# A change to a kernel

A Trainium2 kernel in raw Bass for eight cores. Each change is traced through the code before it is run; then its result is given, and at the end why.

## The inputs

From the reference program:

~~~python
kernel_name = 'mk_adaln_d1_jaxref_1024_b7b79e'
def setup_inputs(seed: int = 0):
    np.random.seed(seed)
    _w = jnp.asarray
    def _L0_attn_setup():
        import jax, jax.numpy as jnp
        import numpy as np
        HID = 1024
        HEADS = 16
        HEAD_DIM = HID // HEADS
        key = jax.random.key(seed)
        ks = jax.random.split(key, 6)
        N, S = (4, 4096)
        scale = 1.0 / np.sqrt(HID)
        return {'x': jax.random.normal(ks[0], (N, S, HID), dtype=jnp.float32), 'Wq': jax.random.normal(ks[1], (HID, HID), dtype=jnp.float32) * scale, 'Wk': jax.random.normal(ks[2], (HID, HID), dtype=jnp.float32) * scale, 'Wv': jax.random.normal(ks[3], (HID, HID), dtype=jnp.float32) * scale, 'Wo': jax.random.normal(ks[4], (HID, HID), dtype=jnp.float32) * scale, 'bo': jnp.zeros((HID,), dtype=jnp.float32)}
    _L0_attn_in = _L0_attn_setup()
    def _L0_ffn_setup():
        import jax, jax.numpy as jnp
        import numpy as np
        B, S, D, E, K = (4, 2048, 1024, 8, 2)
        EPS, W_THRES, TEMP = (0.0001, 0.1, 1.0)
        key = jax.random.key(seed)
        k1, k2, k3, k4, k5 = jax.random.split(key, 5)
        x = jax.random.normal(k1, (B, S, D), dtype=jnp.float32)
        gate_W = jax.random.normal(k2, (D, E), dtype=jnp.float32) * 0.02
        gate_b = jnp.zeros((E,), dtype=jnp.float32)
        expert_W = jax.random.normal(k3, (E, D, D), dtype=jnp.float32) * 0.02
        expert_b = jnp.zeros((E, D), dtype=jnp.float32)
        return {'x': x, 'gate_W': gate_W, 'gate_b': gate_b, 'expert_W': expert_W, 'expert_b': expert_b}
    _L0_ffn_in = _L0_ffn_setup()
    _L0_c = _w((lambda *s: np.random.randn(*s).astype(np.float32) * 0.05)(16, 1024))
    _L0_wmod = _w((lambda *s: np.random.randn(*s).astype(np.float32) * 0.05)(1024, 6 * 1024) * (1024 ** -0.5))
    _d = {
        "L0_attn_x": _L0_attn_in["x"],
        "L0_attn_Wq": _L0_attn_in["Wq"],
        "L0_attn_Wk": _L0_attn_in["Wk"],
        "L0_attn_Wv": _L0_attn_in["Wv"],
        "L0_attn_Wo": _L0_attn_in["Wo"],
        "L0_attn_bo": _L0_attn_in["bo"],
        "L0_ffn_gate_W": _L0_ffn_in["gate_W"],
        "L0_ffn_gate_b": _L0_ffn_in["gate_b"],
        "L0_ffn_expert_W": _L0_ffn_in["expert_W"],
        "L0_ffn_expert_b": _L0_ffn_in["expert_b"],
        "L0_c": _L0_c,
        "L0_wmod": _L0_wmod,
    }
    _x0 = _d["L0_attn_x"]
    _d["L0_attn_x"] = jax.random.normal(jax.random.fold_in(jax.random.key(seed), 1), (16, 2048, 1024), dtype=_x0.dtype)
    del _x0
    return _d
~~~

## The kernel

This version passes the check below. Parts that the changes do not touch are left out, as marked.

~~~python
import numpy as np
import concourse.bass as bass
import concourse.mybir as mybir
from concourse.bass_utils import run_bass_kernel_spmd
F32 = mybir.dt.float32
BF16 = mybir.dt.bfloat16
I32 = mybir.dt.int32
U8 = mybir.dt.uint8
AF = mybir.ActivationFunctionType
ALU = mybir.AluOpType
AX = mybir.AxisListType
HID = 1024
HEADS = 16
HD = 64
NCHUNK = 8
N_SEQ = 2
# ... lines 17 to 20 left out
SEQ = 2048
NT = SEQ // 128
NU = N_SEQ * NT
TRASH = 128
# ... lines 25 to 33 left out
NTH = [sum(1 for m, _ in ORDER[:i + 1] if m == n) for i, (n, _) in enumerate(ORDER)]
NI = len(ORDER)
C_TRI, C_M, C_J, C_J128, C_IOTA, C_P, C_TOK, C_RST, C_ONE, C_SEL, C_DIAG, C_END = np.cumsum(
    [0, 64, 16, NJ, NJ, 128, 1, NT, NEXP * NT, NEXP, HEADS, 128]).tolist()
LN = 8
X1 = 9
MID = 8
RT_D, RT_M, RT_WT, RT_POS, RT_E, RT_OH, RT = 4, 10, 31, 37, 42, 42, 77
# ... lines 42 to 49 stand in the diff
    nc = bass.Bass("TRN2", target_bir_lowering=False,
                   dynamic_dma_scratch_size=16384)
    def din(name, shape):
        return nc.dram_tensor(name, shape, F32, kind="ExternalInput").ap()
    dx = din("x", [N_SEQ * SEQ, HID])
    dwq = din("wq", [HID, HID])
    dwk = din("wk", [HID, HID])
    dwvt = din("wvt", [HID, HID])
# ... lines 58 to 64 left out
    dwmod = din("wmod", [HID, 6 * HID])
# ... lines 66 to 68 left out
    dout = [nc.dram_tensor(f"out{n}", [TRASH + SEQ, HID], F32, kind="ExternalOutput").ap()
            for n in range(N_SEQ)]
    h2scr = [nc.dram_tensor(f"h2scr{n}", [TRASH + SEQ, HID], BF16).ap() for n in range(N_SEQ)]
    modscr = nc.dram_tensor("modscr", [N_SEQ * 6, HID], BF16).ap()
    def wview(d):
        return d.rearrange("(k p) f -> p k f", p=128)
# ... lines 75 to 77 left out
    def at(name, shape, dtype, off):
        return nc.alloc_sbuf_tensor_at(name, shape, dtype, offset=START + off).ap()
    W16 = 16384
    EXP = at("EXP", [128, NEXP, W16], U8, 0)
    WK = at("WK", [128, NCHUNK, HID], BF16, 0)
    WQ = at("WQ", [128, NCHUNK, HID], BF16, W16)
    WVT = at("WVT", [128, NCHUNK, HID], BF16, 2 * W16)
    WVP = [at("WVP0", [128, NCHUNK, HID], BF16, 3 * W16),
           at("WVP1", [128, NCHUNK, HID], BF16, W16)]
# ... lines 87 to 100 stand in the diff
    ball8 = at("ball8", [NEXP, HID], BF16, SC + 26624)
# ... lines 102 to 107 stand in the diff
    t2 = at("t2", [128, HID], F32, RE + 8192)
# ... lines 109 to 121 stand in the diff
        size = int(np.prod(shape[1:])) * (2 if dtype == BF16 else 4)
        a = at(name, shape, dtype, top)
        top += -(-size // 32) * 32
        return a
    garep = place_at("garep", [128, HID], BF16)
    cb1rep = place_at("cb1rep", [128, HID], BF16)
    sbrep = place_at("sbrep", [128, HID], BF16)
# ... lines 129 to 134 stand in the diff
    gbrep = place_at("gbrep", [128, NEXP], F32)
    ctsb = place_at("ctsb", [128, NCHUNK, N_SEQ], F32)
    csil = place_at("csil", [128, NCHUNK, N_SEQ], BF16)
    lnst = [place_at(f"lnst{i}", [128, 16], F32) for i in range(3)]
    ffst = [place_at(f"ffst{i}", [128, 16], F32) for i in range(2)]
    bd8 = place_at("bd8", [128, 128], BF16)
    att = place_at("att", [16, 128], BF16)
    e16 = place_at("e16", [16, 64], F32)
    idx = [place_at(f"idx{n}", [128, NJ], I32) for n in range(N_SEQ)]
# ... lines 144 to 174 left out
    RTS = [Routing(0, 7 * W16), Routing(1, WO_AT)]
    psA = nc.alloc_psum_tensor("psA", [128, 1024], F32).ap()
    psB = nc.alloc_psum_tensor("psB", [128, 1024], F32).ap()
    psC = nc.alloc_psum_tensor("psC", [128, 1024], F32).ap()
    psT = nc.alloc_psum_tensor("psT", [128, 1024], BF16).ap()
    psG = nc.alloc_psum_tensor("psG", [128, 512], F32).ap()
# ... lines 181 to 186 stand in the diff
    d_id = sem("d_id")
    d_cst = sem("d_cst")
    d_cst2 = sem("d_cst2")
# ... lines 190 to 197 stand in the diff
    d_xb = [sem(f"d_xb{i}") for i in range(3)]
    d_xo = [sem(f"d_xo{i}") for i in range(4)]
# ... lines 200 to 204 left out
    d_gb = [sem(f"d_gb{n}") for n in range(N_SEQ)]
    d_hg = [sem(f"d_hg{i}") for i in range(NHG)]
    d_y = [sem(f"d_y{n}") for n in range(N_SEQ)]
# ... lines 208 to 215 stand in the diff
    t_fd = sem("t_fd")
    t_v = sem("t_v")
# ... lines 218 to 220 left out
    t_wt = sem("t_wt")
    t_tb = sem("t_tb")
# ... lines 223 to 228 stand in the diff
    v_rs = sem("v_rs")
    v_ln = sem("v_ln")
    v_mid = sem("v_mid")
    v_fd = sem("v_fd")
    v_x1 = sem("v_x1")
    v_rt = sem("v_rt")
    v_y = sem("v_y")
    s_sil = sem("s_sil")
# ... lines 237 to 244 stand in the diff
    s_T2 = sem("s_T2")
    s_gx = sem("s_gx")
    s_ht = sem("s_ht")
    def pe(t):
        def mod_first():
            def part(j, n, k, ps):
                for h in range(2):
                    m = t.matmul(halves(ps)[h],
                                 csil[:, k, n:n + 1].to_broadcast([128, 128]),
                                 WMB[j][:, k, 512 * h:512 * h + 512],
                                 start=(k == 0), stop=(k == NCHUNK - 1))
                if k == NCHUNK - 1:
                    m.then_inc(t_md, 1)
            t.wait_ge(s_sil, 1)
            for k in range(NCHUNK):
                t.wait_ge(s_wc, k + 1)
                part(0, 0, k, psA)
                part(0, 1, k, psB)
# ... lines 263 to 337 stand in the diff
            c, h = divmod(v, 2)
            ps = psAB[v % 2] if n == 0 else psC
            if v == 0:
# ... lines 341 to 347 stand in the diff
                t.wait_ge(v_fd, 16)
            else:
                t.wait_ge(s_v, NT + v)
            for k in range(NCHUNK):
                for q in range(2):
                    m = t.matmul(halves(ps)[q], WVP[n][:, k, 128 * c:128 * c + 128],
                                 H1T[n][:, k, 1024 * h + 512 * q:1024 * h + 512 * q + 512],
                                 start=(k == 0), stop=(k == NCHUNK - 1))
            m.then_inc(t_v, 1)
        def output(i):
            n, a = divmod(i, NT)
            ps = psAB[i % 2]
# ... lines 360 to 367 left out
            for m8 in range(NCHUNK):
                for h in range(2):
                    t.matmul(halves(ps)[h], SCR[:, a, m8, :], WO[:, m8, 512 * h:512 * h + 512],
                             start=(m8 == 0), stop=False)
            for h in range(2):
                m = t.matmul(halves(ps)[h], onesb[0:1, :], halves(borow)[h],
                             start=False, stop=True)
            m.then_inc(t_o, 1)
        def turn2(i):
            t.wait_ge(v_x1, X1 * (i + 1))
# ... lines 378 to 384 stand in the diff
            m.then_inc(t_T2, 1)
        def gate(i):
            n, u = divmod(i, NT)
            t.wait_ge(s_T2, i + 1)
            if u == 0:
                if n == 0:
                    t.wait_ge(v_mid, MID + 1)
                else:
                    t.wait_ge(s_v, NU)
# ... lines 394 to 426 left out
        def turn3(i):
            if i >= 2:
                t.wait_ge(s_ht, i - 1)
            elif i == 0:
                t.wait_ge(s_T2, NU)
# ... lines 432 to 436 left out
        def expert(i, pieces):
# ... lines 438 to 445 left out
            if i < 2:
                t.wait_ge(v_x1, X1 * NU)
# ... lines 448 to 450 left out
            for w in range(16):
                k, h = divmod(w, 2)
                t.matmul(halves(y)[h], hgT[i % 3][:, k, :], pieces[w][0],
                         start=(k == 0), stop=False)
                if ev is not None:
                    nxt.append(piece(ev, w))
            for h in range(2):
                m = t.matmul(halves(y)[h], eone[n][0:NEXP, j:j + 1].to_broadcast([NEXP, 128]),
                             halves(ball8)[h], start=False, stop=True)
# ... lines 460 to 493 stand in the diff
            if a < NU:
                output(a)
            if 2 <= a < NT + 2:
                values(1, a - 2)
            if 2 <= a < NU + 2:
# ... lines 499 to 520 left out
    def dve(v):
        def cc(a, n):
            return cst[:, a:a + n]
        def bc(ap, k, shape):
            return ap.unsqueeze(k).to_broadcast(shape)
        def mod_first():
# ... lines 527 to 536 stand in the diff
            v.tensor_scalar_add(ca1rep[1], psA, 1.0).then_inc(v_rep, 1)
# ... lines 538 to 551 stand in the diff
                v.wait_ge(v_rs, b + 1)
                v.scalar_tensor_tensor(mrow[0], mrow[1], 2.0, ps,
                                       ALU.mult, ALU.mult).then_inc(v_rs, 1)
                v.wait_ge(v_rs, b + 2)
                v.tensor_scalar_max(mrow[0], mrow[0], 0.25).then_inc(v_rs, 1)
# ... lines 557 to 564 stand in the diff
            if i >= 3:
                v.wait_ge(v_ln, LN * (i - 2))
            for h in range(2):
                v.bn_stats(c[:, 6 * h:6 * h + 6], halves(x)[h]).then_inc(v_ln, 1)
            v.wait_ge(v_ln, b + 2)
# ... lines 570 to 597 stand in the diff
            v.wait_ge(v_mid, b + 3)
            v.tensor_scalar(e16[:, 32:48], e16[:, 0:16], e16[:, 16:17], None,
                            ALU.subtract).then_inc(v_mid, 1)
            v.wait_ge(s_exp, n + 1)
            v.reduce_sum(e16[:, 17:18], e16[:, 32:48], axis=AX.X).then_inc(v_mid, 1)
            v.wait_ge(v_mid, b + 5)
            v.reciprocal(e16[:, 18:19], e16[:, 17:18]).then_inc(v_mid, 1)
            v.wait_ge(v_mid, b + 6)
            v.tensor_scalar(att.rearrange("p (l b) -> p l b", l=8),
                            bc(e16[:, 32:48], 1, [16, 8, 16]), e16[:, 18:19], None,
                            ALU.mult).then_inc(v_mid, 1)
        def block_diagonal(n):
# ... lines 610 to 622 stand in the diff
            x, c = xo[XO[i]], ffst[i % 2]
            v.wait_ge(t_o, i + 1)
# ... lines 625 to 627 left out
            if i == 0:
                v.wait_ge(t_sel, 2)
            else:
                v.wait_ge(v_x1, b)
            v.tensor_mul(t2, psAB[i % 2], garep).then_inc(v_x1, 1)
# ... lines 633 to 636 left out
            for h in range(2):
                v.bn_stats(c[:, 6 * h:6 * h + 6], halves(x)[h]).then_inc(v_x1, 1)
# ... lines 639 to 642 left out
            v.scalar_tensor_tensor(t2, x, c[:, 12:13], cb1rep,
                                   ALU.subtract, ALU.mult).then_inc(v_x1, 1)
# ... lines 645 to 650 left out
            v.scalar_tensor_tensor(h2b[i % 2], t2, c[:, 15:16], sbrep,
                                   ALU.mult, ALU.add).then_inc(v_x1, 1)
        U8 = [128, NT, NEXP]
        U88 = [128, NT, NEXP, NEXP]
        def choose(n):
# ... lines 656 to 659 left out
            if n == 0:
                v.wait_ge(d_cst2, 4 * 16)
                v.wait_ge(t_v, NU)
            else:
                v.wait_ge(t_o, NU)
# ... lines 665 to 676 left out
            v.tensor_tensor(r.B[1].rearrange("p (u g) -> p u g", u=NT),
                            r.B[1].rearrange("p (u g) -> p u g", u=NT),
                            bc(cc(C_TRI, 64), 1, [128, NT, 64]), ALU.mult).then_inc(v_rt, 1)
# ... lines 680 to 682 left out
            v.reduce_sum(r.K, A4, axis=AX.X).then_inc(v_rt, 1)
# ... lines 684 to 686 left out
            v.reduce_sum(r.m, r.P, axis=AX.X).then_inc(v_rt, 1)
# ... lines 688 to 690 left out
            v.tensor_tensor(r.P, r.P, bc(r.n, 2, U8), ALU.mult).then_inc(v_rt, 1)
# ... lines 692 to 694 left out
            v.tensor_tensor(r.P, r.P, r.M, ALU.mult).then_inc(v_rt, 1)
            v.wait_ge(v_rt, b + 15)
            v.reduce_sum(r.m, r.P, axis=AX.X).then_inc(v_rt, 1)
# ... lines 698 to 700 left out
            v.scalar_tensor_tensor(r.W, r.P, 0.5, bc(r.n, 2, U8),
                                   ALU.mult, ALU.mult).then_inc(v_rt, 1)
# ... lines 703 to 706 left out
            v.tensor_tensor(r.Q2, r.Q, bc(r.W, 1, [128, 2, NT, NEXP]),
                            ALU.mult).then_inc(v_rt, 1)
# ... lines 709 to 711 left out
        def place(n):
# ... lines 713 to 717 left out
            v.tensor_copy(r.T, psG[:, 256:384].rearrange("p (u e) -> p e u", u=NT)).then_inc(v_rt, 1)
            v.wait_ge(v_rt, b + 23)
            v.tensor_tensor_scan(r.I.rearrange("p e u -> p (e u)"), cc(C_RST, 128),
                                 r.T.rearrange("p e u -> p (e u)"), 0.0,
                                 ALU.mult, ALU.add).then_inc(v_rt, 1)
# ... lines 723 to 728 left out
            v.reduce_sum(cnt, r3, axis=AX.X).then_inc(v_rt, 1)
            v.wait_ge(v_rt, b + 27)
            v.tensor_tensor_scan(cum, cc(C_ONE, NEXP), cnt, 0.0, ALU.mult, ALU.add).then_inc(v_rt, 1)
# ... lines 732 to 734 left out
            v.scalar_tensor_tensor(r.I, bc(bas, 2, EM), 128.0, r.T,
                                   ALU.mult, ALU.add).then_inc(v_rt, 1)
# ... lines 737 to 740 left out
            v.tensor_tensor(r.Q2, r.Q, bc(r.R, 1, [128, 2, NT, NEXP]),
                            ALU.mult).then_inc(v_rt, 1)
# ... lines 743 to 749 left out
            v.tensor_scalar_add(r.pos, r.pos, 2.0 ** 23).then_inc(v_rt, 1)
            v.wait_ge(v_rt, b + 35)
            v.tensor_scalar(r.j, r.pos, -2.0 ** 23, 128.0, ALU.add,
                            ALU.mult).then_inc(v_rt, 1)
            v.wait_ge(v_rt, b + 36)
            v.tensor_tensor(r.pos, r.slot, r.j, ALU.subtract).then_inc(v_rt, 1)
            JE = [128, NJ, NEXP]
            je = r.B[0][:, 0:NJ * NEXP].rearrange("p (j e) -> p j e", j=NJ)
            v.tensor_tensor(je, bc(cum, 1, JE), bc(cc(C_J, NJ), 2, JE), ALU.is_le).then_inc(v_rt, 1)
            v.wait_ge(v_rt, b + 38)
            v.reduce_sum(r.E, je, axis=AX.X).then_inc(v_rt, 1)
            v.wait_ge(v_rt, b + 39)
            v.tensor_scalar_min(r.E, r.E, float(NEXP - 1)).then_inc(v_rt, 1)
            v.wait_ge(v_rt, b + 40)
            v.tensor_scalar(eone[n], r.E, cc(C_P, 1), None, ALU.is_equal).then_inc(v_rt, 1)
            v.tensor_scalar(eoff[n], r.E, 0.0, None, ALU.add).then_inc(v_rt, 1)
        def onehot(n, c):
# ... lines 767 to 779 left out
            v.tensor_tensor(rhs[:, :, 0, :], oj, bc(cc(C_TOK + u, 4), 2, AJ),
                            ALU.mult).then_inc(v_rt, 1)
            v.tensor_tensor(rhs[:, :, 1, :], oj, bc(r.wk[:, s], 2, AJ),
                            ALU.mult).then_inc(v_rt, 1)
# ... lines 784 to 786 left out
        def finish(n):
# ... lines 788 to 793 left out
            v.scalar_tensor_tensor(idx[n], r.E, cc(C_P, 1), tab[:, 0:NJ],
                                   ALU.mult, ALU.add).then_inc(v_rt, 1)
            v.tensor_copy(wsl[n], tab[:, NJ:2 * NJ]).then_inc(v_rt, 1)
        def combine(i):
# ... lines 798 to 806 left out
            elif i == 4:
                for k in range(2):
                    v.wait_ge(d_h2w[k], 16 * NT)
            elif i == 5:
                v.wait_ge(t_g, NU)
            v.scalar_tensor_tensor(ysb[i % NYS], psAB[i % 2], wsl[n][:, j:j + 1],
                                   gb2[n], ALU.mult, ALU.mult).then_inc(v_y, 1)
# ... lines 814 to 834 stand in the diff
            out_tile(i)
            if i == 17:
# ... lines 837 to 845 left out
        for i in range(NI):
# ... lines 847 to 852 left out
            elif i == 6:
                finish(1)
    def act(s):
        def mod_first():
            s.wait_ge(d_ct, 16)
            s.activation(csil, ctsb, AF.Silu).then_inc(s_sil, 1)
# ... lines 859 to 864 stand in the diff
            s.activation(c[:, 14:15], c[:, 13:14], AF.Sqrt).then_inc(s_ln, 1)
        def turned(i):
            n, u = divmod(i, NT)
# ... lines 868 to 880 stand in the diff
        def values(n, v):
            c, h = divmod(v, 2)
            ps = psAB[v % 2] if n == 0 else psC
# ... lines 884 to 886 left out
            for po in range(2):
                src = ps[64 * po:64 * po + 64, :].rearrange("p (sg m j) -> p j m sg", m=8, j=2)
# ... lines 889 to 896 left out
        def turned2(i):
# ... lines 898 to 900 left out
            else:
                s.wait_ge(d_modw, 64)
            s.activation(h2T.rearrange("p k t -> p (k t)"), psT, AF.Copy).then_inc(s_T2, 1)
        def gate_exps(n):
            s.wait_ge(v_rt, RT * n + RT_D)
            s.activation(RTS[n].P, RTS[n].P, AF.Exp).then_inc(s_gx, 1)
# ... lines 907 to 921 stand in the diff
                exps(1)
        for a in range(NU + 2):
# ... lines 924 to 927 left out
            if a < NU:
# ... lines 929 to 932 left out
        for i in range(NI):
            s.wait_ge(t_tr, i + 1)
            if i >= 3:
                s.wait_ge(t_y, i - 2)
# ... lines 937 to 948 stand in the diff
        def gather(i):
            n, j = ORDER[i]
# ... lines 951 to 961 left out
        def scatter(i):
# ... lines 963 to 966 left out
                    g.wait_ge(d_x1w[k], 16 * sum(b == k for b in XO[:NT * (n + 1)]))
            if NTH[i] > 1:
# ... lines 969 to 994 stand in the diff
        load_expert(5)
# ... lines 996 to 998 left out
        g.wait_ge(t_v, NU)
# ... lines 1000 to 1017 left out
    def sp(y):
        def ln_load(i):
            if i >= 3:
                y.wait_ge(v_ln, LN * (i - 3) + 5)
            y.dma_start(xb[i % 3], dx[128 * i:128 * i + 128, :]).then_inc(d_xb[i % 3], 16)
# ... lines 1023 to 1027 left out
        def out_load(i):
            b = XO[i]
            if XON[i] > 1:
# ... lines 1031 to 1038 stand in the diff
            y.wait_ge(v_x1, X1 * i + 2)
            y.dma_start(dout[n][r:r + 128, :], xo[XO[i]]).then_inc(d_x1w[XO[i]], 16)
        def h2_store(i):
            n, u = divmod(i, NT)
            r = TRASH + 128 * u
# ... lines 1044 to 1067 stand in the diff
                out_load(i + 3)
            elif XO_LATE <= i + 1 < NU:
                out_load(i + 1)
# ... lines 1071 to 1083 left out
        y.wait_ge(d_z, 64)
# ... lines 1085 to 1111 left out
        Wq.reshape(HID, HEADS, HD).transpose(0, 2, 1).reshape(HID, HID), dtype=f32)
    wk_p = np.ascontiguousarray(
        Wk.reshape(HID, HEADS, HD).transpose(0, 2, 1).reshape(HID, HID), dtype=f32)
    wvt_p = np.ascontiguousarray(
        Wv.T.reshape(HEADS, 8, 8, HID).transpose(1, 2, 0, 3).reshape(HID, HID), dtype=f32)
# ... lines 1117 to 1155 left out
~~~

## The check

Each version is built for the chip and then run in the instruction-level simulator with its race detector on. The run must end, and the outputs must be finite and agree with the reference within bounds. A version can fail by a data race, a semaphore race, a deadlock, NaN or inf, wrong values, a read of memory that it has not written, or a refusal by the build. The simulator fills memory that was never written with NaN and refuses most reads of bytes that still belong to an earlier tile. The race detector takes semaphore waits and drains, with what follows from them, as order. Queue order serves between TensorE's matmuls and transposes, except in the row-tile case below; on another engine it does not order a compute instruction's write after an earlier compute instruction's read, whatever the distance. It also counts as data races, when nothing orders them, two engines on one PSUM bank and 32-partition quadrant, reads included; two matmuls from different row tiles of one tiling mode into one bank and quadrant; and two Pool instructions in which different Q7 cores both read or both write the same 16 partitions, the cores being counted from each operand's start partition. A wait on an engine's compute instruction covers its earlier compute instructions. Most reads of SBUF or PSUM bytes last written under another tensor's name are refused, padding included.

## Change 1, to the kernel above

~~~diff
--- before.py
+++ after.py
@@ -42,8 +42,8 @@
 XO_LATE = 26
 XO = [i % (4 if i < XO_LATE else 2) for i in range(NU)]
 XON = [XO[:i + 1].count(b) for i, b in enumerate(XO)]
-ROW_AT = {8: 2, 13: 3, 19: 4, 22: 5}
-FOLD_AT = 24
+ROW2_AT = 9
+GA, GE = 4, 9
 def halves(ap):
     return ap[:, 0:512], ap[:, 512:1024]
 def build_program():
@@ -87,14 +87,13 @@
     H1T = [at(f"H1T{n}", [128, NCHUNK, SEQ], BF16, (4 + 2 * n) * W16) for n in range(N_SEQ)]
     WM = at("WM", [128, 2, NCHUNK, HID], F32, 4 * W16)
     WMB = [at("WMB0", [128, NCHUNK, HID], BF16, 3 * W16),
-           at("WMB1", [128, NCHUNK, HID], BF16, 2 * W16)]
+           at("WMB1", [128, NCHUNK, HID], BF16, W16)]
     SC = NEXP * W16
     SCR = at("SCR", [128, HEADS, 8, 128], BF16, SC)
-    xb = [at(f"xb{i}", [128, HID], F32, SC + 4096 * i) for i in range(3)]
-    t1 = at("t1", [128, HID], F32, SC + 12288)
-    hb = [at(f"hb{i}", [128, HID], BF16, SC + 16384 + 2048 * i) for i in range(2)]
-    ksb = [at(f"ksb{i}", [128, HID], BF16, SC + 20480 + 2048 * i) for i in range(2)]
-    qsb = [at(f"qsb{i}", [128, HID], BF16, SC + 24576 + 2048 * i) for i in range(2)]
+    HR = at("HR", [128, NT, HID], BF16, SC)
+    WM4 = [at(f"WM4{i}", [128, NCHUNK, HID], BF16, SC + W16 * i) for i in range(2)]
+    xb = [at(f"xb{i}", [128, HID], F32, 2 * W16 + 4096 * i) for i in range(3)]
+    t1 = at("t1", [128, HID], F32, 2 * W16 + 12288)
     hg = [at(f"hg{i}", [128, HID], BF16, SC + 2048 * i) for i in range(NHG)]
     hgT = [at(f"hgT{i}", [128, NCHUNK, 128], BF16, SC + 16384 + 2048 * i) for i in range(3)]
     gb2 = [at(f"gb2{n}", [128, HID], BF16, SC + 22528 + 2048 * n) for n in range(N_SEQ)]
@@ -102,6 +101,7 @@
     ysb = [at("ysb0", [128, HID], F32, SC + 28672)]
     WO_AT = SC + 2 * W16
     WO = at("WO", [128, NCHUNK, HID], BF16, WO_AT)
+    G = at("G", [128, NCHUNK, HID], BF16, WO_AT)
     RE = WO_AT + W16
     xo = ([at(f"xo{i}", [128, HID], F32, RE + 4096 * i) for i in range(2)]
           + [at(f"xo{i}", [128, HID], F32, 8192 + 4096 * (i - 2)) for i in (2, 3)])
@@ -109,13 +109,15 @@
     h2b = [at(f"h2b{i}", [128, HID], BF16, RE + 12288 + 2048 * i) for i in range(2)]
     h2T = at("h2T", [128, NCHUNK, 128], BF16, RE + 16384)
     ysb += [at(f"ysb{i}", [128, HID], F32, RE + 4096 * (i - 1)) for i in range(1, NYS)]
-    esb = at("esb", [128, 128], F32, RE + 8192)
-    mrow = [at(f"mrow{i}", [N_SEQ, HID], F32, RE + 4096 * i) for i in range(2)]
+    sarep = [at(f"sarep{n}", [128, HID], BF16, RE + 2048 * n) for n in range(N_SEQ)]
+    ca1rep = [at(f"ca1rep{n}", [128, HID], BF16, RE + 4096 + 2048 * n) for n in range(N_SEQ)]
+    mrow = [at(f"mrow{i}", [N_SEQ, HID], F32, RE + 8192 + 4096 * i) for i in range(2)]
     mrowb = at("mrowb", [N_SEQ, HID], BF16, RE + 16384)
-    sarep = [at("sarep0", [128, HID], BF16, SC + 28672), at("sarep1", [128, HID], BF16, RE + 12288)]
-    ca1rep = [at("ca1rep0", [128, HID], BF16, SC + 30720), at("ca1rep1", [128, HID], BF16, RE + 14336)]
-    zero = at("zero", [128, HID], F32, RE + 8192)
-    zerob = at("zerob", [128, HID], BF16, RE + 4096)
+    tsb = [at(f"tsb{i}", [128, 512], BF16, RE + 18432 + 1024 * i) for i in range(2)]
+    esb = at("esb", [128, 128], F32, RE + 20480)
+    nid = at("nid", [128, HID], BF16, RE + 22528)
+    zero = at("zero", [128, HID], F32, SC + 16384)
+    zerob = at("zerob", [128, HID], BF16, SC + 20480)
     top = RE + 18432
     def place_at(name, shape, dtype):
         nonlocal top
@@ -129,6 +131,7 @@
     borow = place_at("borow", [1, HID], BF16)
     cst = place_at("consts", [128, C_END], F32)
     id128 = place_at("id128", [128, 128], BF16)
+    idS = place_at("idS", [128, 128], BF16)
     trib = place_at("trib", [128, 128], BF16)
     onesb = place_at("onesb", [128, 128], BF16)
     gatew = place_at("gatew", [128, NCHUNK, NEXP], BF16)
@@ -181,6 +184,23 @@
     psAB = (psA, psB)
     psH = (psT, psC[:, 512:1024].bitcast(BF16))
     psL = (psG[:, 0:128], psC[:, 0:128])
+    psM = (psT.bitcast(F32), psC)
+    G_A = [(0, 0, 512, psA[:, 0:512], True), (0, 512, 1024, psA[:, 512:1024], True),
+           (1, 128, 640, psB[:, 0:512], True), (1, 640, 1024, psB[:, 512:896], False),
+           (7, 896, 1024, psB[:, 896:1024], True), (4, 512, 1024, psC[:, 0:512], True)]
+    G_B = [(2, 256, 768, psC[:, 512:1024], True), (2, 768, 1024, psG[:, 0:256], False),
+           (6, 768, 1024, psG[:, 256:512], True)]
+    G_C = [(3, 384, 896, psA[:, 0:512], True), (3, 896, 1024, psA[:, 512:640], False),
+           (5, 640, 1024, psA[:, 640:1024], True)]
+    BANK_A = [(psA[:, 0:512], 0), (psA[:, 512:1024], None), (psB[:, 0:512], 0),
+              (psB[:, 512:1024], 3), (psC[:, 0:512], 0)]
+    BANK_B = [(psC[:, 512:1024], 0), (psG, 2)]
+    BANK_C = [(psA[:, 0:512], 0), (psA[:, 512:1024], 1)]
+    OUT_A = [(0, 0, 1024, psA), (1, 128, 1024, psB[:, 0:896]),
+             (7, 896, 1024, psB[:, 896:1024]), (4, 512, 1024, psC[:, 0:512])]
+    OUT_B = [(2, 256, 768, psC[:, 512:1024]), (2, 768, 1024, psG[:, 0:256]),
+             (6, 768, 1024, psG[:, 256:512]), (3, 384, 1024, psA[:, 0:640]),
+             (5, 640, 1024, psA[:, 640:1024])]
     def sem(name):
         return nc.alloc_semaphore(name)
     d_ct = sem("d_ct")
@@ -190,8 +210,9 @@
     d_wm = [[sem(f"d_wm{j}{k}") for k in range(NCHUNK)] for j in range(2)]
     d_wmj = sem("d_wmj")
     d_modw = sem("d_modw")
-    d_wk = [sem(f"d_wk{k}") for k in range(NCHUNK)]
-    d_wq = [sem(f"d_wq{k}") for k in range(NCHUNK)]
+    d_wk = sem("d_wk")
+    d_wq = sem("d_wq")
+    d_wm4 = sem("d_wm4")
     d_wo = sem("d_wo")
     d_wvt = sem("d_wvt")
     d_z = sem("d_z")
@@ -208,8 +229,10 @@
     t_md = sem("t_md")
     t_row = sem("t_row")
     t_T = sem("t_T")
-    t_k = sem("t_k")
-    t_q = sem("t_q")
+    t_ga = sem("t_ga")
+    t_gb = sem("t_gb")
+    t_gt = sem("t_gt")
+    t_t = sem("t_t")
     t_e = sem("t_e")
     t_sel = sem("t_sel")
     t_att = sem("t_att")
@@ -223,6 +246,7 @@
     t_tr = sem("t_tr")
     t_y = sem("t_y")
     v_one = sem("v_one")
+    v_nid = sem("v_nid")
     v_wc = sem("v_wc")
     v_rep = sem("v_rep")
     v_row = sem("v_row")
@@ -237,8 +261,10 @@
     s_wc = sem("s_wc")
     s_ln = sem("s_ln")
     s_T = sem("s_T")
-    s_k = sem("s_k")
-    s_q = sem("s_q")
+    s_rep = sem("s_rep")
+    s_g = sem("s_g")
+    s_gt = sem("s_gt")
+    s_t = sem("s_t")
     s_exp = sem("s_exp")
     s_v = sem("s_v")
     s_x1 = sem("s_x1")
@@ -263,75 +289,150 @@
             for k in range(NCHUNK):
                 t.wait_ge(v_wc, k + 1)
                 part(1, 0, k, psC)
-            t.wait_ge(v_rep, 1)
+            t.wait_ge(s_rep, 1)
             for k in range(NCHUNK):
                 part(1, 1, k, psA)
         def mod_row(j):
-            t.wait_ge(d_wmj, 16 * (j - 1))
+            if j < 4:
+                t.wait_ge(d_wmj, 16 * (j - 1))
+            else:
+                t.wait_ge(d_wm4, 16 * (j - 3))
             if j == 2:
-                t.wait_ge(v_rep, 3)
-            else:
-                t.wait_ge(v_row, j - 2)
-            if j == 4:
-                t.wait_ge(v_mid, 8)
+                ps = (psC[0:N_SEQ, 512:1024], psG[0:N_SEQ, :])
+                t.wait_ge(v_rep, 2)
+            else:
+                ps = halves(psC[0:N_SEQ, :])
+                if j == 3:
+                    t.wait_ge(s_g, 2 * GE)
+                elif j == 4:
+                    t.wait_ge(s_t, 4 * NCHUNK)
+                else:
+                    t.wait_ge(v_mid, 2 * MID)
+            W = WMB[0] if j < 4 else WM4[j - 4]
             for k in range(NCHUNK):
                 for h in range(2):
-                    m = t.matmul(halves(psC)[h][0:N_SEQ, :], csil[:, k, :],
-                                 WMB[0][:, k, 512 * h:512 * h + 512],
+                    m = t.matmul(ps[h], csil[:, k, :], W[:, k, 512 * h:512 * h + 512],
                                  start=(k == 0), stop=(k == NCHUNK - 1))
             m.then_inc(t_row, 1)
         def turn(i):
+            n, u = divmod(i, NT)
             t.wait_ge(v_ln, LN * (i + 1))
             if i == 0:
                 t.wait_ge(d_id, 16)
+            elif i > NT and u % 2 == 1 and u // 2 < NCHUNK - 1:
+                t.wait_ge(s_gt, u // 2 + 1)
             else:
                 t.wait_ge(s_T, i)
             for k in range(NCHUNK):
                 m = t.transpose(psT[:, 128 * k:128 * k + 128],
-                                hb[i % 2][:, 128 * k:128 * k + 128], id128[:])
+                                HR[:, u, 128 * k:128 * k + 128], id128[:])
             m.then_inc(t_T, 1)
-        def project(i, W, loaded, ps, done):
+        def gram(u, banks, blocks):
+            if u == 0:
+                for ps, pos in banks:
+                    a = 512 if pos is None else 384 - 128 * pos
+                    t.matmul(ps, id128[:], nid[:, a:a + 512], start=True, stop=False)
+            for r, a, b, ps, last in blocks:
+                m = t.matmul(ps, HR[:, u, 128 * r:128 * r + 128], HR[:, u, a:b],
+                             start=False, stop=(u == NT - 1 and last))
+            return m
+        def gram_first(i):
             n, u = divmod(i, NT)
-            for k in range(NCHUNK):
-                if i == 0:
-                    t.wait_ge(loaded[k], 16)
-                for h in range(2):
-                    m = t.matmul(halves(ps)[h], H1T[n][:, k, 128 * u:128 * u + 128],
-                                 W[:, k, 512 * h:512 * h + 512],
-                                 start=(k == 0), stop=(k == NCHUNK - 1))
-            m.then_inc(done, 1)
-        def energy(i):
-            n, u = divmod(i, NT)
-            t.wait_ge(s_q, i + 1)
-            if i == NT:
-                t.wait_ge(v_mid, 1)
-            for b in range(8):
-                m = t.matmul(psG[:, 0:128], qsb[i % 2][:, 128 * b:128 * b + 128],
-                             ksb[i % 2][:, 128 * b:128 * b + 128],
-                             start=(u == 0 and b == 0), stop=(u == NT - 1 and b == 7))
+            t.wait_ge(v_ln, LN * (i + 1))
+            if i == 0:
+                t.wait_ge(v_nid, 3)
+                t.wait_ge(v_rep, 2)
+                t.wait_ge(s_rep, 2)
+            elif u == 0:
+                t.wait_ge(s_g, GE)
+            m = gram(u, BANK_A, G_A)
+            if u == NT - 1:
+                m.then_inc(t_ga, 1)
+        def gram_rest(n, c):
+            us = range(4 * c, 4 * c + 4)
+            if c == 0:
+                if n == 0:
+                    t.wait_ge(v_row, 1)
+                else:
+                    t.wait_ge(s_t, 2 * NCHUNK)
+                    t.wait_ge(v_mid, 1)
+            for u in us:
+                gram(u, BANK_B, G_B)
+            if c == 0:
+                t.wait_ge(s_g, GE * n + 1)
+            for u in us:
+                gram(u, BANK_C, G_C).then_inc(t_gb, 1)
+        def gram_turn(n, g):
+            i = NCHUNK - 2 - g
+            if g == 0:
+                t.wait_ge(s_g, GE * (n + 1))
+            if n == 0:
+                t.wait_ge(s_T, NT + 2 * g + 1)
+            elif g == 0:
+                t.wait_ge(v_mid, MID)
+            else:
+                t.wait_ge(s_gt, NCHUNK - 1 + g)
+            for j in range(i + 1, NCHUNK):
+                m = t.transpose(psT[:, 128 * (j - i - 1):128 * (j - i)],
+                                G[:, i, 128 * j:128 * j + 128], id128[:])
+            m.then_inc(t_gt, 1)
+        def gk(n, w):
+            i, h = NCHUNK - 1 - w // 2, w % 2
+            x = 2 * NCHUNK * n + w
+            ps = halves(psC)[1] if n == 0 else halves(psC)[w % 2]
+            if w == 0:
+                t.wait_ge(s_g, GE * (n + 1))
+                if n == 0:
+                    t.wait_ge(d_wk, 16)
+                else:
+                    t.wait_ge(v_row, 2)
+            elif n == 0:
+                t.wait_ge(s_t, w)
+            elif w >= 2:
+                t.wait_ge(s_t, x - 1)
+            if i < NCHUNK - 1 and h == 0:
+                t.wait_ge(s_gt, (NCHUNK - 1) * n + NCHUNK - 1 - i)
+            for j in range(NCHUNK):
+                t.matmul(ps, G[:, j, 128 * i:128 * i + 128], halves(WK[:, j, :])[h],
+                         start=(j == 0), stop=False)
+            t.matmul(ps, idS[:], halves(WK[:, i, :])[h], start=False, stop=True).then_inc(t_t, 1)
+        def energy(n, w):
+            i, h = NCHUNK - 1 - w // 2, w % 2
+            t.wait_ge(s_t, 2 * NCHUNK * n + w + 1)
+            if n == 0 and w == 0:
+                t.wait_ge(d_wq, 16)
+            for b in range(4):
+                c = 512 * h + 128 * b
+                m = t.matmul(psG[:, 0:128], WQ[:, i, c:c + 128],
+                             tsb[w % 2][:, 128 * b:128 * b + 128],
+                             start=(w == 0 and b == 0), stop=(w == 2 * NCHUNK - 1 and b == 3))
             m.then_inc(t_e, 1)
         def mid_sel(n):
-            t.wait_ge(v_row, 2 if n == 0 else 4)
-            if n:
-                t.wait_ge(v_fd, 8)
+            if n == 0:
+                t.wait_ge(s_T, NU)
+            else:
+                t.wait_ge(v_row, 3)
             t.wait_ge(v_mid, MID * n + 1)
-            t.matmul(psC[0:16, 0:128], cst[:, C_SEL:C_DIAG], esb[:],
+            t.matmul(psM[n][0:16, 0:128], cst[:, C_SEL:C_DIAG], esb[:],
                      start=True, stop=True).then_inc(t_sel, 1)
         def mid_att(n):
             t.wait_ge(v_mid, MID * n + 7)
-            t.matmul(psC[:, 0:128], att,
+            t.matmul(psM[n][:, 0:128], att,
                      id128[0:16, 0:16].unsqueeze(1).to_broadcast([16, 8, 16]),
                      start=True, stop=True).then_inc(t_att, 1)
         def fold(n, k):
+            ps = (psB, psC)[n]
             if k == 0:
-                t.wait_ge(v_mid, MID * n + 8)
+                t.wait_ge(v_mid, MID * (n + 1))
                 if n == 0:
                     t.wait_ge(d_wvt, 16)
+                    t.wait_ge(s_g, GE + 3)
+                else:
                     t.wait_ge(v_row, 4)
             else:
                 t.wait_ge(v_fd, 8 * n + k)
             for g in range(8):
-                m = t.matmul(psC[:, 128 * g:128 * g + 128],
+                m = t.matmul(ps[:, 128 * g:128 * g + 128],
                              WVT[:, g, 128 * k:128 * k + 128], bd8[:], start=True, stop=True)
             m.then_inc(t_fd, 1)
         def values(n, v):
@@ -341,7 +442,7 @@
                 t.wait_ge(v_fd, 8 * (n + 1))
             if n == 0:
                 if v < 2:
-                    t.wait_ge((s_k, s_q)[v], NU)
+                    t.wait_ge(s_g, 2 * GE)
                 else:
                     t.wait_ge(s_v, v - 1)
             elif v == 0:
@@ -378,7 +479,7 @@
             if i:
                 t.wait_ge(s_T2, i)
             else:
-                t.wait_ge(s_T, NU)
+                t.wait_ge(s_gt, 2 * (NCHUNK - 1))
             for k in range(NCHUNK):
                 m = t.transpose(psT[:, 128 * k:128 * k + 128],
                                 h2b[i % 2][:, 128 * k:128 * k + 128], id128[:])
@@ -460,34 +561,46 @@
             m.then_inc(t_y, 1)
             return ev, nxt
         mod_first()
-        turn(0)
-        for i in range(NU):
-            if i + 1 < NU:
-                turn(i + 1)
-            t.wait_ge(s_T, i + 1)
-            if i == 0:
-                t.wait_ge(v_rep, 4)
-            else:
-                t.wait_ge(s_k, i)
-            project(i, WK, d_wk, psA, t_k)
-            if i:
-                energy(i - 1)
-            project(i, WQ, d_wq, psB, t_q)
-            if i in ROW_AT:
-                mod_row(ROW_AT[i])
-            if i == NT + 1:
+        for i in range(NT):
+            turn(i)
+            gram_first(i)
+            if i == ROW2_AT:
+                mod_row(2)
+        for c in range(4):
+            gram_rest(0, c)
+        for w in range(NT):
+            turn(NT + w)
+            if w % 2 == 0 and w // 2 < NCHUNK - 1:
+                gram_turn(0, w // 2)
+            gk(0, w)
+            if w:
+                energy(0, w - 1)
+            gram_first(NT + w)
+        energy(0, NT - 1)
+        for c in range(4):
+            gram_rest(1, c)
+            if c == 1:
                 mid_sel(0)
-            if i == NT + 2:
-                mid_att(0)
-            if i >= FOLD_AT:
-                fold(0, i - FOLD_AT)
-        energy(NU - 1)
+        mid_att(0)
+        mod_row(3)
+        for w in range(NT):
+            if w % 2 == 0 and w // 2 < NCHUNK - 1:
+                gram_turn(1, w // 2)
+            gk(1, w)
+            if w:
+                energy(1, w - 1)
+            if w % 2:
+                fold(0, w // 2)
+        energy(1, NT - 1)
+        mod_row(4)
         for v in range(NT):
             values(0, v)
             if v == 1:
                 mid_sel(1)
             if v == 3:
                 mid_att(1)
+            if v == 4:
+                mod_row(5)
             if 5 <= v < 13:
                 fold(1, v - 5)
         for a in range(NU + 3):
@@ -527,10 +640,6 @@
             for k in range(NCHUNK):
                 v.wait_ge(d_wm[1][k], 16)
                 v.tensor_copy(WMB[1][:, k, :], WM[:, 1, k, :]).then_inc(v_wc, 1)
-            v.wait_ge(t_md, 1)
-            v.tensor_copy(sarep[0], psA).then_inc(v_rep, 1)
-            v.wait_ge(t_md, 2)
-            v.tensor_copy(sarep[1], psB).then_inc(v_rep, 1)
             v.wait_ge(t_md, 3)
             v.tensor_scalar_add(ca1rep[0], psC, 1.0).then_inc(v_rep, 1)
             v.wait_ge(t_md, 4)
@@ -538,14 +647,19 @@
         def mod_row(j):
             ps = psC[0:N_SEQ, :]
             v.wait_ge(t_row, j - 1)
-            if j > 2:
+            if j == 2:
+                for h, p in enumerate((psC[0:N_SEQ, 512:1024], psG[0:N_SEQ, :])):
+                    v.tensor_copy(halves(mrow[0])[h], p).then_inc(v_rs, 1)
+                v.wait_ge(v_rs, 2)
+                ps = mrow[0]
+            else:
                 v.wait_ge(d_modw, 16 * (j - 2))
             if j == 3:
                 v.tensor_copy(mrowb, ps).then_inc(v_row, 1)
             elif j == 4:
                 v.tensor_scalar_add(mrowb, ps, 1.0).then_inc(v_row, 1)
             else:
-                b = 0 if j == 2 else 3
+                b = 2 if j == 2 else 5
                 if j == 5:
                     v.wait_ge(v_row, 1)
                 v.tensor_scalar(mrow[1], ps, 0.0, 0.5, ALU.is_ge, ALU.subtract).then_inc(v_rs, 1)
@@ -557,8 +671,7 @@
                 v.wait_ge(v_rs, b + 3)
                 v.scalar_tensor_tensor(mrowb, mrow[1], 2.0, mrow[0],
                                        ALU.mult, ALU.mult).then_inc(v_row, 1)
-        def ln_tile(i):
-            n = i // NT
+        def ln_stats(i):
             b = LN * i
             x, c = xb[i % 3], lnst[i % 3]
             v.wait_ge(d_xb[i % 3], 16 * (i // 3 + 1))
@@ -570,28 +683,35 @@
             v.bn_aggr(c[:, 12:14], c[:, 0:12]).then_inc(v_ln, 1)
             v.wait_ge(v_ln, b + 3)
             v.tensor_scalar_add(c[:, 13:14], c[:, 13:14], EPS_LN).then_inc(v_ln, 1)
+        def ln_norm(i):
+            n, u = divmod(i, NT)
+            b = LN * i
+            x, c = xb[i % 3], lnst[i % 3]
             if i == 0:
-                v.wait_ge(v_rep, 4)
+                v.wait_ge(v_rep, 1)
             v.scalar_tensor_tensor(t1, x, c[:, 12:13], ca1rep[n],
                                    ALU.subtract, ALU.mult).then_inc(v_ln, 1)
             v.wait_ge(s_ln, i + 1)
             v.reciprocal(c[:, 15:16], c[:, 14:15]).then_inc(v_ln, 1)
             v.wait_ge(v_ln, b + 6)
-            if i >= 2:
-                v.wait_ge(t_T, i - 1)
-            v.scalar_tensor_tensor(hb[i % 2], t1, c[:, 15:16], sarep[n],
+            if u == 0:
+                v.wait_ge(s_rep, n + 1)
+            if i == 8:
+                v.wait_ge(d_z, 64)
+            if n:
+                v.wait_ge(t_gb, u + 1)
+            v.scalar_tensor_tensor(HR[:, u, :], t1, c[:, 15:16], sarep[n],
                                    ALU.mult, ALU.add).then_inc(v_ln, 2)
         def energies(n):
             b = MID * n
             v.wait_ge(t_e, NT * (n + 1))
             if n == 0:
                 v.wait_ge(d_cst, 16)
-                v.wait_ge(d_z, 64)
             else:
                 v.wait_ge(t_sel, 1)
             v.tensor_tensor(esb, psG[:, 0:128], cc(C_DIAG, 128), ALU.mult).then_inc(v_mid, 1)
             v.wait_ge(t_sel, n + 1)
-            v.reduce_sum(e16[:, 0:16], psC[0:16, 0:128].rearrange("p (d b) -> p b d", d=8),
+            v.reduce_sum(e16[:, 0:16], psM[n][0:16, 0:128].rearrange("p (d b) -> p b d", d=8),
                          axis=AX.X).then_inc(v_mid, 1)
             v.wait_ge(v_mid, b + 2)
             v.reduce_max(e16[:, 16:17], e16[:, 0:16], axis=AX.X).then_inc(v_mid, 1)
@@ -610,13 +730,13 @@
             v.wait_ge(t_att, n + 1)
             if n:
                 v.wait_ge(t_fd, 8)
-            v.tensor_tensor(bd8, psC[:, 0:128], cc(C_DIAG, 128), ALU.mult).then_inc(v_mid, 1)
+            v.tensor_tensor(bd8, psM[n][:, 0:128], cc(C_DIAG, 128), ALU.mult).then_inc(v_mid, 1)
         def folded(n, k):
             v.wait_ge(t_fd, 8 * n + k + 1)
             if n and k == 0:
-                v.wait_ge(t_q, NU)
+                v.wait_ge(t_e, 2 * NT)
             v.tensor_copy(WVP[n][:, k, :].rearrange("p (a d) -> p a d", a=HEADS),
-                          psC.rearrange("p (d a) -> p a d", a=HEADS)).then_inc(v_fd, 1)
+                          (psB, psC)[n].rearrange("p (d a) -> p a d", a=HEADS)).then_inc(v_fd, 1)
         def out_tile(i):
             n = i // NT
             b = X1 * i
@@ -814,21 +934,28 @@
         v.memset(onesb, 1.0).then_inc(v_one, 1)
         v.memset(zero, 0.0).then_inc(v_one, 1)
         v.memset(zerob, 0.0).then_inc(v_one, 1)
+        v.memset(nid, 0.0).then_inc(v_nid, 1)
+        v.wait_ge(d_id, 16)
+        v.tensor_scalar(idS, id128, float(SEQ), None, ALU.mult).then_inc(v_nid, 1)
+        v.wait_ge(v_nid, 1)
+        v.tensor_scalar(nid[:, 384:512], id128, -float(SEQ), None, ALU.mult).then_inc(v_nid, 1)
+        ln_stats(0)
         mod_first()
         for i in range(NU):
-            ln_tile(i)
-            if i - 3 in ROW_AT:
-                mod_row(ROW_AT[i - 3])
-            if i == NT + 3:
-                energies(0)
-            if i == NT + 5:
-                block_diagonal(0)
-            if i >= FOLD_AT + 3:
-                folded(0, i - FOLD_AT - 3)
-        for k in range(NU - FOLD_AT - 3, 8):
+            if i:
+                ln_stats(i)
+            ln_norm(i)
+            if i == ROW2_AT + 1:
+                mod_row(2)
+        energies(0)
+        block_diagonal(0)
+        mod_row(3)
+        for k in range(8):
             folded(0, k)
+        mod_row(4)
         energies(1)
         block_diagonal(1)
+        mod_row(5)
         for k in range(8):
             folded(1, k)
         for i in range(NU):
@@ -859,6 +986,9 @@
             for k in range(NCHUNK):
                 s.wait_ge(d_wm[0][k], 16)
                 s.activation(WMB[0][:, k, :], WM[:, 0, k, :], AF.Copy).then_inc(s_wc, 1)
+            for n in range(N_SEQ):
+                s.wait_ge(t_md, n + 1)
+                s.activation(sarep[n], psAB[n], AF.Copy).then_inc(s_rep, 1)
         def ln_std(i):
             c = lnst[i % 3]
             s.wait_ge(v_ln, LN * i + 4)
@@ -868,13 +998,30 @@
             s.wait_ge(t_T, i + 1)
             s.activation(H1T[n][:, :, 128 * u:128 * u + 128],
                          psT.rearrange("p (k t) -> p k t", k=NCHUNK), AF.Copy).then_inc(s_T, 1)
-        def keys_queries(i):
-            s.wait_ge(t_k, i + 1)
-            if i >= 2:
-                s.wait_ge(t_e, i - 1)
-            s.activation(ksb[i % 2], psA, AF.Copy).then_inc(s_k, 1)
-            s.wait_ge(t_q, i + 1)
-            s.activation(qsb[i % 2], psB, AF.Copy).then_inc(s_q, 1)
+        def gram_out(outs):
+            for r, a, b, ps in outs:
+                s.activation(G[:, r, a:b], ps, AF.Copy).then_inc(s_g, 1)
+        def gram_first_out(n):
+            s.wait_ge(t_ga, n + 1)
+            if n:
+                s.wait_ge(t_t, 2 * NCHUNK)
+            gram_out(OUT_A)
+        def gram_rest_out(n):
+            s.wait_ge(t_gb, NT * (n + 1))
+            gram_out(OUT_B)
+        def gram_turned(n, g):
+            i = NCHUNK - 2 - g
+            s.wait_ge(t_gt, (NCHUNK - 1) * n + g + 1)
+            s.activation(G[:, i + 1:NCHUNK, 128 * i:128 * i + 128],
+                         psT[:, 0:128 * (g + 1)].rearrange("p (j t) -> p j t", j=g + 1),
+                         AF.Copy).then_inc(s_gt, 1)
+        def gk(n, w):
+            x = 2 * NCHUNK * n + w
+            s.wait_ge(t_t, x + 1)
+            if x >= 2:
+                s.wait_ge(t_e, x - 1)
+            s.activation(tsb[w % 2], halves(psC)[1] if n == 0 else halves(psC)[w % 2],
+                         AF.Copy).then_inc(s_t, 1)
         def exps(n):
             s.wait_ge(v_mid, MID * n + 4)
             s.activation(e16[:, 32:48], e16[:, 32:48], AF.Exp, scale=0.125).then_inc(s_exp, 1)
@@ -907,15 +1054,27 @@
         mod_first()
         ln_std(0)
         ln_std(1)
-        turned(0)
         for i in range(NU):
-            if i + 2 < NU:
+            if i + 2 < NU and i != NT - 1:
                 ln_std(i + 2)
-            if i + 1 < NU:
-                turned(i + 1)
-            keys_queries(i)
-            if i == NT + 1:
-                exps(0)
+            if i == NT:
+                gram_rest_out(0)
+            turned(i)
+            w = i - NT
+            if w >= 0:
+                if w % 2 == 0 and w // 2 < NCHUNK - 1:
+                    gram_turned(0, w // 2)
+                gk(0, w)
+            if i == NT - 1:
+                gram_first_out(0)
+                ln_std(i + 2)
+        gram_first_out(1)
+        exps(0)
+        gram_rest_out(1)
+        for w in range(NT):
+            if w % 2 == 0 and w // 2 < NCHUNK - 1:
+                gram_turned(1, w // 2)
+            gk(1, w)
         for v in range(NT):
             values(0, v)
             if v == 2:
@@ -937,12 +1096,6 @@
             s.activation(hgT[i % 3].rearrange("p k t -> p (k t)"), psH[i % 2],
                          AF.Copy).then_inc(s_ht, 1)
     def pool(g):
-        def mod_row(j):
-            g.dma_start(WMB[0], wview(dwmod[:, HID * j:HID * (j + 1)])).then_inc(d_wmj, 16)
-        def row_out(j):
-            g.wait_ge(v_row, j - 1)
-            g.dma_start(modscr.rearrange("(n j) f -> j n f", n=N_SEQ)[j],
-                        mrowb).then_inc(d_modw, 16)
         def load_expert(e, ks=slice(0, NCHUNK)):
             g.dma_start(EXP[:, e, :].bitcast(BF16).rearrange("p (k f) -> p k f", k=NCHUNK)[:, ks],
                         wview(dexp[e])[:, ks]).then_inc(d_ex[e], 16)
@@ -969,26 +1122,28 @@
                 g.wait_ge(d_y[n], 16 * (NTH[i] - 1))
             g.indirect_dma_start(dout[n], bass.IndirectOffsetOnAxis(idx[n][:, j:j + 1], 0),
                                  ysb[i % NYS], None, compute_op=ALU.add).then_inc(d_y[n], 16)
+        def mod_row(j, W, done):
+            g.dma_start(W, wview(dwmod[:, HID * j:HID * (j + 1)])).then_inc(done, 16)
         g.dma_start(id128, did).then_inc(d_id, 16)
-        for k in range(NCHUNK):
-            g.dma_start(WK[:, k, :], wview(dwk)[:, k, :]).then_inc(d_wk[k], 16)
-        for k in range(NCHUNK):
-            g.dma_start(WQ[:, k, :], wview(dwq)[:, k, :]).then_inc(d_wq[k], 16)
+        g.wait_ge(d_wm[1][5], 16)
+        g.dma_start(WK, wview(dwk)).then_inc(d_wk, 16)
         g.wait_ge(t_md, 2)
-        mod_row(2)
+        mod_row(2, WMB[0], d_wmj)
+        g.wait_ge(t_md, 4)
+        g.dma_start(WQ, wview(dwq)).then_inc(d_wq, 16)
         g.dma_start(trib, dtri).then_inc(d_cst2, 16)
         g.dma_start(gatew, wview(dgw)).then_inc(d_cst2, 16)
         g.dma_start(borow, dbo).then_inc(d_cst2, 16)
         g.dma_start(gbrep, dgbr).then_inc(d_cst2, 16)
+        g.wait_ge(t_row, 1)
+        mod_row(3, WMB[0], d_wmj)
+        g.wait_ge(v_ln, LN * NU)
+        g.dma_start(WVT, wview(dwvt)).then_inc(d_wvt, 16)
+        g.wait_ge(t_gb, 2 * NT)
+        mod_row(4, WM4[0], d_wm4)
+        mod_row(5, WM4[1], d_wm4)
+        g.wait_ge(t_t, 4 * NCHUNK)
         g.dma_start(WO, wview(dwo)).then_inc(d_wo, 16)
-        g.wait_ge(t_md, 4)
-        g.dma_start(WVT, wview(dwvt)).then_inc(d_wvt, 16)
-        for j in range(2, 6):
-            if j > 2:
-                g.wait_ge(t_row, j - 2)
-                mod_row(j)
-            row_out(j)
-        g.wait_ge(t_k, NU)
         load_expert(0, slice(0, 4))
         g.wait_ge(t_v, NT)
         load_expert(4)
@@ -1031,8 +1186,14 @@
                 y.wait_ge(v_x1, X1 * max(k for k in range(i) if XO[k] == b) + 7)
                 y.wait_ge(d_x1w[b], 16 * (XON[i] - 1))
             elif b >= 2:
-                y.wait_ge(t_k, NU)
+                y.wait_ge(t_t, 4 * NCHUNK)
+            elif i == 0:
+                y.wait_ge(v_ln, LN * NU)
             y.dma_start(xo[b], dx[128 * i:128 * i + 128, :]).then_inc(d_xo[b], 16)
+        def row_out(j):
+            y.wait_ge(v_row, j - 1)
+            y.dma_start(modscr.rearrange("(n j) f -> j n f", n=N_SEQ)[j],
+                        mrowb).then_inc(d_modw, 16)
         def x1_store(i):
             n, u = divmod(i, NT)
             r = TRASH + 128 * u
@@ -1044,24 +1205,31 @@
             y.wait_ge(v_x1, X1 * (i + 1))
             y.dma_start(h2scr[n][r:r + 128, :], h2b[i % 2]).then_inc(d_h2w[i % 2], 16)
         y.dma_start(ctsb, dct.rearrange("(k p) n -> p k n", p=128)).then_inc(d_ct, 16)
-        ln_load(0)
+        for i in range(3):
+            ln_load(i)
         for j in range(2):
             for k in range(NCHUNK):
                 y.dma_start(WM[:, j, k, :], dwmod[128 * k:128 * k + 128,
                                                   HID * j:HID * (j + 1)]).then_inc(d_wm[j][k], 16)
-        ln_load(1)
-        ln_load(2)
         y.dma_start(cst, dcst).then_inc(d_cst, 16)
-        y.wait_ge(v_one, 3)
-        for n in range(N_SEQ):
-            y.dma_start(dout[n][0:TRASH, :], zero).then_inc(d_z, 16)
-            y.dma_start(h2scr[n][0:TRASH, :], zerob).then_inc(d_z, 16)
         for i in range(3, NU):
             ln_load(i)
+            if i == 4:
+                y.wait_ge(v_one, 3)
+                for n in range(N_SEQ):
+                    y.dma_start(dout[n][0:TRASH, :], zero).then_inc(d_z, 16)
+                    y.dma_start(h2scr[n][0:TRASH, :], zerob).then_inc(d_z, 16)
+            if i == NT + 2:
+                row_out(2)
+        for i in range(2):
+            out_load(i)
+        row_out(3)
+        row_out(4)
+        out_load(2)
+        row_out(5)
         y.wait_ge(d_modw, 64)
+        y.wait_ge(t_sel, 2)
         reps(0)
-        for i in range(3):
-            out_load(i)
         for i in range(NU):
             x1_store(i)
             if i + 3 < XO_LATE:
~~~

### Trace

**Step 1. Hunks in order.**
- Constants: `ROW_AT`/`FOLD_AT` go; `ROW2_AT=9`, `GA`, `GE=9` come.
- SBUF: `WMB1` to W16; `xb`/`t1` to 2·W16; `HR` and `WM4` on SC; `G` on `WO`; `sarep`, `ca1rep`, `mrow` on RE; `tsb`, `esb`, `nid` from RE+18432; `zero`/`zerob` at SC+16384; `idS` added.
- PSUM: `psM`, the `G_*`, `BANK_*` and `OUT_*` tables.
- Semaphores: `d_wk`/`d_wq` become single; `d_wm4`, `t_ga`, `t_gb`, `t_gt`, `t_t`, `v_nid`, `s_rep`, `s_g`, `s_gt`, `s_t` are new.
- PE: projections replaced by Gram, `gram_turn`, `gk`, new `energy`; `mod_row`, `fold`, `mid_*` re-gated.
- DVE: `ln_tile` split, `HR` written, `mod_row(2)` staged through `mrow[0]`.
- ACT: `sarep`, Gram evacuation, `tsb`.
- Pool and SP: loads reordered; `row_out` moves to SP.

**Step 2. Does `top = RE + 18432` overlap the new buffers?** `garep` lands on `tsb` (RE+18432), `cb1rep` on `esb` (RE+20480), `sbrep` on `nid` (RE+22528 to 24576). They are loaded by `reps(0)`, now behind `y.wait_ge(t_sel, 2)`. That increment follows `v_mid` 9, hence `t_e` 32, on PE after every read of `tsb` and `nid`, and the `mid_sel(1)` matmul itself reads `esb`. Closed.

**Step 3. Other SBUF aliases.**
- `WQ` over `WMB1` waits `t_md` 4.
- `WVT` over `xb`/`t1` waits `v_ln` 256.
- `zero`/`zerob` occupy `HR` rows 8 to 10; `ln_norm(8)` waits `d_z` 64.
- `xo[0]`, `xo[1]` over `sarep`/`ca1rep` follow `v_ln` 256.
- `WO` over `G`, `xo[2]` and the half `load_expert(0)` over `WK` wait `t_t` 32, the total of `gk`.
- `t2` over `mrow[0]` on DVE: `folded(1,0)` waits `t_fd` 9, behind `fold(1,0)`'s `v_row` 4, so the last `mrow` reads are ordered.
- `H1T0` over `WM`: `turned(0)` follows `t_T`, `v_ln` 8, and `s_rep` 1, after ACT's `WM` reads.

**Step 4. Gram arithmetic and first reads.** `nid` is zero with −2048·I at 384:512. Position 0 slices 384:896, position 3 slices 0:512, `None` slices 512:1024, so each diagonal block lines up: row 7 at `psB` 896 is position 3, row 6 at `psG` 256 is position 2, row 5 at `psA` 640 is position 1. Every row r is stored from 128r up, and `gram_turned` supplies the strict lower blocks: g=0 writes G[7] columns 768:896, read by `gk` at w=2 after `s_gt` 1. `idS` adds the diagonal back. `v_nid` 3 precedes the first seed matmul.

**Step 5. PSUM banks, n=0.** `mod_row(2)` uses `psC1` and `psG` while `psC0` stays open in `gram_first`; the DVE copies read only those two banks, and `gram_rest(0,0)` waits `v_row` 1. The `psA` reseed waits `s_g` 1, after its only reader. `gram_first(16)` waits `s_g` 9, all nine evacuations. At w=1, `turn(17)` waits `s_gt` 1; at w=2, `gram_turn(0,1)` waits `s_T` 19; at w=15, `turn(31)` waits `s_T` 31. `gk(0,w)` waits `s_t` w on `psC1`. No bank is shared by two engines here.

**Step 6. PSUM banks, n=1.** `gram_rest(1,0)` waits `s_t` 16 and `v_mid` 1, so `psC1` and `psG` are free. `mid_sel(0)` writes `psT` after `s_T` 32; `gram_turn(1,0)` waits `v_mid` 8. `mod_row(3)` waits `s_g` 18; `gk(1,0)` waits `v_row` 2. From w=2, `s_t` 16+w−1 is exactly the evacuation two back. `fold(0,0)` on `psB` waits `s_g` 12, its last `psB` evacuation, and `values(0,0)` waits `v_fd` 8. Clean.

**Step 7. Is there a circular wait?** ACT at i=15 needs `turned(15)`, then `gram_first_out(0)`, then `ln_std(17)`; DVE reaches `ln_stats(17)` after `ln_norm(16)`, which needs `t_gb` 1, which needs `s_g` 1 from the evacuation already ahead of `ln_std(17)`. `exps(0)` needs `mid_sel(0)` at c=1, which needs `s_g` 10, `s_T` 32 and `v_mid` 1. `mod_row(3)` on DVE needs `row_out(2)`, issued on SP after `ln_load(18)`. `mod_row(4)` and `(5)` need `row_out(3)` and `(4)`, which follow `v_row` 2 and 3. No cycle appears.

**Step 8. DVE same-engine order.** `ca1rep[1]` is read from i=16, while `ln_norm(0)` waits only `v_rep` 1. `mod_row(2)` waits `t_row` 1, and PE issued that after `v_rep` 2, so the write is ordered. `t1` is rewritten after `v_ln` b+3. The `v_rs` counts run 2,3,4,5 for row 2 and start at 5 for row 5, matching b.

**Step 9. DMA semaphores with several loads.** `d_wmj`: row 3's load waits `t_row` 1, which needs `d_wmj` 16, so the two never overlap. `d_modw`: `row_out(j)` waits `v_row`, and each DVE row waits the previous `d_modw` count, so it is serial. `d_z` is waited only at 64 in the printed lines.

Now `d_wm4`. Pool issues:

`g.wait_ge(t_gb, 2 * NT)`
`mod_row(4, WM4[0], d_wm4)`
`mod_row(5, WM4[1], d_wm4)`

Nothing stands between the two loads, and both add 16 to `d_wm4`. PE's first consumer waits `t.wait_ge(d_wm4, 16 * (j - 3))`, which for j=4 is 16. Could another line hold load 5 until that wait is met? The next Pool wait, `t_t` 32, stands after both issues. PE's other wait for j=4, `s_t` 32, says nothing about the DMAs.

The Trainium skill's "DMA: Bandwidth & Descriptors" says a DMA's 16 comes from engines that finish independently, that two in-flight DMAs sharing one semaphore let a wait pass on increments of the later one, and that one queue does not order them. So 8 increments from load 4 and 8 from load 5 satisfy the wait with half of `WM4[0]` missing. The j=5 wait for 32 is sound.

**Step 10. Does `SCR` overwrite `WM4[1]` before `mod_row(5)` reads it?** `WM4[1]` covers heads 8 to 15 of `SCR`; by the rearrange, v=8 would be the first such write. The writing lines are left out. PE issues `mod_row(5)` at v=4, before `values(0,8)`.

**Step 11. Weighing.** Aliases, banks, counts and blocking order hold on the printed lines. The one unclosed place is `d_wm4`: a wait for 16 that increments of either of two unordered DMAs can meet. It is there on every schedule as a defect of the semaphore, whereas stale data in `mod_row(4)` is only possible. The forecast is a semaphore race on `d_wm4` at the wait for row 4; the remaining doubt is whether the detector credits the Pool queue's order.

Verdict before the run: it fails with a semaphore race (chance of passing: 13 in 100).

### Result

The version failed with a semaphore race.

~~~text
SemaphoreRace: PE (I-1705) waits for semaphore $124 d_wm4 >= 16, which can be met by Pool (I-11528) (incremented it to 16) and also by Pool (I-11529) (incremented it to 32): on hardware the wait may pass after either.
~~~

## Trying a fix

Step 9 found this fault. PE (I-1705) is the row 4 wait for `d_wm4` at 16; Pool I-11528 and I-11529 are the two loads with no wait between them. Each load needs its own semaphore; that keeps both in flight, which a Pool wait between them would not.

~~~diff
--- before.py
+++ after.py
@@ -213,5 +213,5 @@
     d_wk = sem("d_wk")
     d_wq = sem("d_wq")
-    d_wm4 = sem("d_wm4")
+    d_wm4 = [sem(f"d_wm4{i}") for i in range(2)]
     d_wo = sem("d_wo")
     d_wvt = sem("d_wvt")
@@ -297,5 +297,5 @@
                 t.wait_ge(d_wmj, 16 * (j - 1))
             else:
-                t.wait_ge(d_wm4, 16 * (j - 3))
+                t.wait_ge(d_wm4[j - 4], 16)
             if j == 2:
                 ps = (psC[0:N_SEQ, 512:1024], psG[0:N_SEQ, :])
@@ -1141,6 +1141,6 @@
         g.dma_start(WVT, wview(dwvt)).then_inc(d_wvt, 16)
         g.wait_ge(t_gb, 2 * NT)
-        mod_row(4, WM4[0], d_wm4)
-        mod_row(5, WM4[1], d_wm4)
+        mod_row(4, WM4[0], d_wm4[0])
+        mod_row(5, WM4[1], d_wm4[1])
         g.wait_ge(t_t, 4 * NCHUNK)
         g.dma_start(WO, wview(dwo)).then_inc(d_wo, 16)
~~~

Each semaphore now receives one DMA's 16, so each wait can be met only by the load of the buffer that PE then reads. The other printed shared semaphores are serialized by waits or awaited at their total. One more semaphore is allocated, while the change had dropped fourteen by merging `d_wk` and `d_wq`. No SBUF moves and no order is lost. A second fault hidden behind this one, perhaps at a left-out line, is the main risk. Chance of passing: 83 in 100.

The patched version passed the check.

The run confirms that the shared count was the only fault the check found in this version; the patched version was not run on a chip. The patch cures the fault: each wait now has one DMA as its source. It adds no order between the two loads and gives up no part of the change. The printed lines show no other place to mend, and the left-out loads were not judged.

## Why change 1 failed

The DMA page of the Trainium skill gives the rule: a DMA's 16 comes engine by engine, issue order on a queue does not order completion, and so a wait below the total of two DMAs in flight can be met partly by the later one.

Before the change `g.wait_ge(t_row, j - 2)` stood before each later load. PE gives that count after its wait for the load before, so `d_wmj` never had two loads in flight.

A chip could be harmed: the page reports stale data observed on trn2 from this pattern, so `mod_row(4)` could multiply part of `WM4[0]` before it lands (not run).

The trace in hindsight. The forecast was right and for the real cause. Step 9 decided it, with the wait of 16 for j=4. Recounted: 16·(4−3)=16 is less than the total of the two loads, and 16·(5−3)=32 is that total, so the wait for row 5 was sound. `d_wmj` is serial, since row 3's load waits `t_row` 1.

Step 10 rested on left-out lines for the writes of `SCR`, which it said. The pass of the patched version shows that the check finds nothing further in the aliases, banks and blocking order of steps 2 to 8; it settles nothing about a chip. The trace named no second fault.

To carry over. When two DMAs can be in flight together, as after a change that prefetches loads that used to be serialised, check whether they add to one semaphore and whether any wait asks for less than their total. If one does, give each load its own semaphore, wait for the total, or put a wait between the loads.
